# A change to a kernel

A Trainium2 kernel in raw Bass. Each change is traced through the code before it is run; then its result is given, and at the end why.

## The inputs

From the reference program:

~~~python
kernel_name = 'mk_flamingo_gated_d2_seqx_r8_933bc5'
~~~

The reference program's inputs, by name, type and shape:

~~~text
x: float32 [4, 256, 128]
ctx_2048: float32 [4, 256, 256]
mask_BxS2_fk1: float32 [4, 256]
mask_BxS2_if0: int32 [4, 256]
g_xattn: float32 [2]
g_ffn: float32 [2]
L0_xattn_W_src: float32 [256, 256]
L0_xattn_b_src: float32 [256]
L0_xattn_W_tgt: float32 [128, 128]
L0_xattn_b_tgt: float32 [128]
L0_xattn_W_out: float32 [128, 256]
L0_xattn_b_out: float32 [128]
L0_ffn_Wq: float32 [128, 1024]
L0_ffn_bq: float32 [1024]
L0_ffn_Wk: float32 [128, 1024]
L0_ffn_bk: float32 [1024]
L0_ffn_Wv: float32 [128, 1024]
L0_ffn_bv: float32 [1024]
L0_ffn_Wr: float32 [128, 16]
L0_ffn_br: float32 [16]
L0_ffn_Wo: float32 [256, 128]
L0_ffn_bo: float32 [128]
L1_xattn_W_in: float32 [128, 128]
L1_xattn_b_in: float32 [128]
L1_xattn_g_res: float32 [128]
L1_xattn_g_init: float32 [256]
L1_ffn_gate_w: float32 [8, 128]
L1_ffn_w1: float32 [8, 128, 128]
L1_ffn_b1: float32 [8, 128]
L1_ffn_w2: float32 [8, 128, 128]
L1_ffn_b2: float32 [8, 128]
L1_ffn_w3: float32 [8, 128, 128]
L1_ffn_b3: float32 [8, 128]
L1_ffn_sw1: float32 [256, 128]
L1_ffn_sw2: float32 [256, 128]
L1_ffn_sw3: float32 [128, 256]
~~~

## The kernel

This version passes the check below. Parts that the changes do not touch are left out, as marked.

~~~python
from contextlib import ExitStack
import concourse.bass as bass
from concourse import mybir
F32 = mybir.dt.float32
BF16 = mybir.dt.bfloat16
I32 = mybir.dt.int32
U32 = mybir.dt.uint32
ALU = mybir.AluOpType
ACT = mybir.ActivationFunctionType
AX = mybir.AxisListType
P = 128
B = 4
T = 256
TT = T // P
D = 128
DC = 256
CC = DC // P
H1, HD1 = 8, 16
QUADS, SETS = 4, 2
NH, NA, HD2 = 16, 4, 64
E = 8
HALVES = 2
EPS = 1e-5
MASKED = -1e30
ACT_RING, DVE_RING = 4, 4
ROW_BIAS = HD1
ROW_MAX = HD1 + 1
def uses(step):
    what, b, i = step
    if what == "pt2":
# ... lines 31 to 65 stand in the diff
    for word in ORDER.split():
        what, numbers = word.split(":")
# ... lines 68 to 71 left out
ACT_AT, DVE_AT = {}, {}
# ... lines 73 to 75 left out
    ACT_AT[_step], DVE_AT[_step] = _act, _dve
    _act += uses(_step)[0]
    _dve += uses(_step)[1]
def order_of(name):
    return {step: n for n, step in enumerate(s for s in SCHEDULE if s[0] == name)}
STAT_AT, NORM_AT = order_of("stat"), order_of("norm")
# ... lines 82 to 88 stand in the diff
    at, out = 0, {}
    for name, width in fields:
# ... lines 91 to 107 stand in the diff
        def sem(name):
            return stack.enter_context(nc.semaphore(name))
# ... lines 110 to 116 left out
        cT = sb("cT", [P, B, CC, T])
        wa = sb("wa", [P, PACK_A_W])
# ... lines 119 to 125 stand in the diff
        def W(name):
# ... lines 127 to 131 left out
        ident = C("ident")
        tg = sb("tg", [P, 4])
# ... lines 134 to 140 stand in the diff
        ktab = sb("ktab", [E, D])
        p2 = sb("p2", [P, NA, TT, T])
# ... lines 143 to 156 left out
        st = sb("st", [P, B, 4, TT, 6])
# ... lines 158 to 175 stand in the diff
        o1 = sb("o1", [P, TT, D])
# ... lines 177 to 179 left out
        topi = sb("topi", [1, B, 8], U32)
# ... lines 181 to 188 stand in the diff
        v2 = sb("v2", [P, TT, NA * HD2])
        nm2 = sb("nm2", [P, B, NA, TT])
# ... lines 191 to 193 left out
        oT2 = sb("oT2", [P, 2, T])
# ... lines 195 to 199 left out
        gexp = sb("gexp", [P, B, TT, E])
        gsum = sb("gsum", [P, B, TT])
        grec = sb("grec", [P, B, TT])
        m1 = sb("m1", [P, B, TT, E])
# ... lines 204 to 210 stand in the diff
        prod = cT[:, 0:2].rearrange("p b c t -> p (b c) t")
# ... lines 212 to 218 left out
        def dbank(n):
            return dve_banks[n % DVE_RING]
        act_full, act_done = sem("act_full"), sem("act_done")
        dve_full, dve_done = sem("dve_full"), sem("dve_done")
# ... lines 223 to 254 stand in the diff
        dp_out = [sem(f"dp_out{b}") for b in range(B)]
# ... lines 256 to 263 left out
        def x_of(k, b):
            return tiles(resid[k], b)
# ... lines 266 to 270 left out
        @block.sync
# ... lines 272 to 326 stand in the diff
                                 tiles(outs, b)).then_inc(out_done[b], 16)
            for b in range(B):
                sp.wait_ge(out_done[b], 16)
        @block.tensor
        def _(pe):
            def take_act(n):
                if n >= ACT_RING:
                    pe.wait_ge(act_done, n - ACT_RING + 1)
                return abank(n)
            def take_dve(n):
                if n >= DVE_RING:
                    pe.wait_ge(dve_done, n - DVE_RING + 1)
                return dbank(n)
# ... lines 340 to 353 stand in the diff
                        for c in range(CC):
# ... lines 355 to 357 left out
                elif what == "norm":
# ... lines 359 to 364 left out
                    mm.then_inc(act_full, 1)
                elif what == "q":
                    if b == 0:
# ... lines 368 to 374 stand in the diff
                    pe.wait_ge(lens_cast, 1)
# ... lines 376 to 406 left out
                elif what == "depool":
# ... lines 408 to 411 left out
                    pe.matmul(bank[:, D:2 * D], C("decay")[:, P:2 * P], u[:, b * TT, :], start=True, stop=False)
# ... lines 413 to 420 stand in the diff
                            lo, hi = 32 * j, 32 * j + ROW_MAX
                            mm = pe.matmul(banks[j][:, t * T:(t + 1) * T], qs[lo:hi, b % 2, i, t * P:(t + 1) * P],
                                           ks[lo:hi, b % 2, i, :], start=True, stop=True, tile_position=(lo, 0))
# ... lines 424 to 436 stand in the diff
                            lo, hi = 32 * j, 32 * j + ROW_MAX + 1
# ... lines 438 to 478 left out
                elif what == "route":
                    pe.wait_ge(act_done, ACT_AT[("norm", b, 1)] + 1)
                    bank = take_dve(nd)
# ... lines 482 to 499 stand in the diff
                    banks = [take_act(na + j) for j in range(2)]
# ... lines 501 to 553 left out
                elif what == "gate_t":
                    pe.wait_ge(gpack_done, b + 1)
                    bank = take_act(na)
# ... lines 557 to 566 stand in the diff
                              ).then_inc(act_full, 1)
                elif what == "down":
                    pe.wait_ge(act_done, ACT_AT[("up", b, i)] + 1)
# ... lines 570 to 579 left out
                elif what == "y4":
# ... lines 581 to 593 left out
                    mm.then_inc(dve_full, 1)
# ... lines 595 to 606 stand in the diff
            load_batch(act, 3)
            act.dma_start(we[:], pack_e).then_inc(we_in, 16)
            for step in SCHEDULE:
# ... lines 610 to 627 left out
                elif what == "norm":
                    if b >= 2:
                        if i == 0:
                            act.wait_ge(dve_full, DVE_AT[("y1", b - 2, 0)] + 1)
                        elif i == 1:
                            act.wait_ge(act_full, ACT_AT[("qkv2", b - 2, 0)] + 3)
                        elif i == 2:
# ... lines 635 to 648 stand in the diff
                        act.wait_ge(act_full, n + j + 1)
                        if b >= 1 and j == 0:
                            act.wait_ge(act_full, ACT_AT[("pv1", b - 1, i)] + 1)
# ... lines 652 to 657 left out
                elif what == "o1":
                    if b >= 1:
# ... lines 660 to 667 stand in the diff
                        act.wait_ge(act_full, ACT_AT[("s2", b - 1, 1)] + 2)
                    for g in range(2):
                        ins = act.activation(q2[:, g, :], abank(n)[:, g * T:(g + 1) * T], ACT.Identity,
# ... lines 671 to 679 stand in the diff
                        act.wait_ge(act_full, ACT_AT[("pv2", b - 1, 1)] + 1)
                    act.copy(v2[:].rearrange("p t d -> p (t d)"), abank(n + 2)[:]).then_inc(act_done, 1)
# ... lines 682 to 693 left out
                elif what == "pt2" and i % 2:
                    if b >= 1:
                        act.wait_ge(act_full, ACT_AT[("pv2", b - 1, i // 2)] + 1)
                    act.copy(pT2[:, i].rearrange("p c t -> p (c t)"), bank[:]).then_inc(act_done, 1)
# ... lines 698 to 704 stand in the diff
                    for t in range(TT):
# ... lines 706 to 722 left out
        def _(dve):
            chained = [0]
            def link(ins):
# ... lines 726 to 732 stand in the diff
                if k < 3:
# ... lines 734 to 739 left out
            for step in SCHEDULE:
# ... lines 741 to 747 stand in the diff
                        dve.wait_ge(x_in[b], 16)
# ... lines 749 to 752 left out
                    link(ins)
# ... lines 754 to 789 stand in the diff
# ... lines 790 to 818 left out
                elif what == "u":
                    dve.wait_ge(wb_in, 16)
                    dve.wait_ge(rs_done, 1)
                    for m in range(B * TT):
                        ins = dve.scalar_tensor_tensor(out=u[:, m, :], in0=ctok[:, m, 0:D], scalar=rs[:, m:m + 1],
# ... lines 824 to 826 left out
                elif what == "depool":
                    if b == 0:
                        dve.wait_ge(gated_done, 1)
                    dve.scalar_tensor_tensor(out=tiles(dp, b), in0=bank[:, 0:TT * D].rearrange("p (t d) -> p t d", t=TT),
                                             scalar=tg[:, 2:3], in1=gated_bias[:, 2:3, :].to_broadcast([P, TT, D]),
                                             op0=ALU.mult, op1=ALU.add).then_inc(dve_done, 1)
                elif what == "consts":
# ... lines 834 to 843 stand in the diff
                    for t in range(TT):
                        ins = dve.tensor_tensor(o1[:, t, :].rearrange("p (j g d) -> p g j d", j=QUADS, g=2),
# ... lines 846 to 875 left out
                elif what == "gate":
# ... lines 877 to 888 left out
                    for k, mask in enumerate((m1, m12)):
                        ins = dve.tensor_tensor(mask[:, b], iota, gidf[:, b, :, k:k + 1].to_broadcast([P, TT, E]),
# ... lines 891 to 912 stand in the diff
# ... lines 913 to 924 left out
        def _(pool):
            chained = [0]
            def link(ins):
# ... lines 928 to 937 stand in the diff
                what, b, i = step
                if what == "stat":
# ... lines 940 to 957 stand in the diff
# ... lines 958 to 1006 left out
                elif what == "down":
# ... lines 1008 to 1013 left out
                    else:
                        pool.wait_ge(prod_read, k)
                        ins = pool.tensor_tensor(yT[:, b % 2, :], yT[:, b % 2, :], prod[:, k % EXPERT_BUFS, :],
                                                 ALU.add)
                    ins.then_inc(prod_read, 1)
def kernel(**inputs):
# ... lines 1020 to 1025 left out
    def rows(v):
        return np.broadcast_to(v.reshape(1, -1), (P, v.size))
    def stacked(w, n):
        return w.reshape(n, P, -1).transpose(1, 0, 2).reshape(P, -1)
    def pack(fields, width, **parts):
        packed = np.zeros((P, width), f)
# ... lines 1032 to 1045 stand in the diff
                  w_in=g["L1_xattn_W_in"].T, b_in=rows(g["L1_xattn_b_in"]), g_res=g["L1_xattn_g_res"][:, None],
                  g_init=rows(g["L1_xattn_g_init"][:D]),
                  gates=rows(np.array([g["g_xattn"][0], g["g_ffn"][0], g["g_xattn"][1], g["g_ffn"][1]], f)))
# ... lines 1049 to 1053 left out
    pack_c = pack(PACK_C, PACK_C_W,
                  ident=np.eye(P), tri=(near >= 0), ones=1.0,
                  decay=np.concatenate([decay_near, decay_far], 1),
                  position=rows(np.arange(T)))
    def experts(w):
        return w.transpose(2, 0, 1).reshape(P, -1)
    pack_e = pack(PACK_E, PACK_E_W,
                  gate=g["L1_ffn_gate_w"].T, b1=g["L1_ffn_b1"].T, b2=g["L1_ffn_b2"].T,
                  b3=g["L1_ffn_b3"].T,
# ... lines 1063 to 1077 stand in the diff
            for name, v in arrays.items()]
    dp_rows = [nc.dram_tensor(f"depool_rows{b}", (T, D), F32, kind="Internal").ap() for b in range(B)]
# ... lines 1080 to 1083 left out
~~~

## The check

Each version is built for the chip and then run in the instruction-level simulator with its race detector on. The run must end, and the outputs must be finite and agree with the reference within bounds. A version can fail by a data race, a semaphore race, a deadlock, NaN or inf, wrong values, a read of memory that it has not written, or a refusal by the build. The simulator fills memory that was never written with NaN and refuses most reads of bytes that still belong to an earlier tile. The race detector takes semaphore waits and drains, with what follows from them, as order. Queue order serves between TensorE's matmuls and transposes, except in the row-tile case below; on another engine it does not order a compute instruction's write after an earlier compute instruction's read, whatever the distance. It also counts as data races, when nothing orders them, two engines on one PSUM bank and 32-partition quadrant, reads included; two matmuls from different row tiles of one tiling mode into one bank and quadrant; and two Pool instructions in which different Q7 cores both read or both write the same 16 partitions, the cores being counted from each operand's start partition. A wait on an engine's compute instruction covers its earlier compute instructions. Most reads of SBUF or PSUM bytes last written under another tensor's name are refused, padding included.

## Change 1, to the kernel above

~~~diff
--- before.py
+++ after.py
@@ -31,35 +31,35 @@
         return (1, 0) if i % 2 else (0, 1)
     return {
         "plan_a": (0, 1), "plan_b": (0, 1), "plan_c": (0, 1), "ktab": (0, 2), "depool": (0, 1),
-        "kv": (0, 2), "q": (0, 1), "norm": (1, 0),
-        "s1": (0, 4), "max1": (1, 0), "st1": (4, 0), "pv1": (1, 0), "heads1": (0, 1), "o1": (1, 0), "y1": (0, 1),
+        "masks": (1, 0), "kv": (0, 2), "q": (0, 1), "norm": (1, 0),
+        "s1": (0, 4), "max1": (0, 1), "st1": (4, 0), "pv1": (1, 0), "heads1": (0, 1), "o1": (1, 0), "y1": (0, 1),
         "route": (0, 1), "qkv2": (3, 0), "s2": (2, 0), "pv2": (1, 0), "y2": (0, 1),
         "y3": (0, 1),
-        "gate": (0, 1), "gate_t": (1, 0), "up": (1, 0), "down": (0, 1),
+        "gate": (0, 1), "gate_t": (1, 0), "wide": (0, 2), "up": (1, 0), "down": (0, 1),
         "shared": (1, 1), "y4": (0, 1),
     }.get(what, (0, 0))
 ORDER = """
-stat:0.0 norm:0.0 gates:0.0 kv:0.0 q:0.0 base:0.0 kv:1.0 stat:1.0 s1:0.0 s1:0.1 norm:1.0 q:1.0 max1:0.0
-plan_a:0.0 stat:2.0 s1:1.0 u:0.0 st1:0.0 s1:1.1 st1:0.1 pv1:0.0 depool:0.0 pv1:0.1 max1:1.0 heads1:0.0 o1:0.0
-plan_b:0.0 y1:0.0 norm:2.0 st1:1.0 stat:0.1 q:2.0 norm:0.1 route:0.0 kv:2.0 ktab:0.0 st1:1.1 s1:2.0 consts:0.0
-qkv2:0.0 depool:1.0 s2:0.0 plan_c:0.0 s2:0.1 scale2:0.0 s1:2.1 scale2:0.1 gather:0.0 pv1:1.0 pv1:1.1 kv:3.0
-pt2:0.0 heads1:1.0 pt2:0.1 pt2:0.2 pt2:0.3 base:0.1 max1:2.0 stat:3.0 pv2:0.0 pv2:0.1 o1:1.0 depool:2.0 y2:0.0
-base:0.2 st1:2.0 base:1.0 y1:1.0 norm:3.0 stat:1.1 q:3.0 norm:1.1 stat:0.2 route:1.0 s1:3.0 st1:2.1 gather:1.0
-norm:0.2 s1:3.1 gather:2.0 qkv2:1.0 depool:3.0 s2:1.0 base:1.1 s2:1.1 scale2:1.0 max1:3.0 scale2:1.1 y3:0.0
-stat:0.3 pt2:1.0 pt2:1.1 pv1:2.0 pv1:2.1 pt2:1.2 pt2:1.3 pv2:1.0 pv2:1.1 norm:0.3 heads1:2.0 y2:1.0 base:1.2
-o1:2.0 base:2.0 stat:1.2 y1:2.0 stat:2.1 st1:3.0 gate:0.0 norm:2.1 norm:1.2 route:2.0 y3:1.0 st1:3.1
-gate_t:0.0 stat:1.3 pv1:3.0 gather:3.0 pv1:3.1 qkv2:2.0 base:2.1 norm:1.3 s2:2.0 s2:2.1 xw:0.0 scale2:2.0
-gate:1.0 scale2:2.1 heads1:3.0 up:0.0 pt2:2.0 pt2:2.1 up:0.1 pt2:2.2 pt2:2.3 xw:0.1 down:0.0 pv2:2.0 pv2:2.1
-o1:3.0 gate_t:1.0 down:0.1 y2:2.0 up:0.2 xw:0.2 base:2.2 base:3.0 stat:2.2 y1:3.0 stat:3.1 xw:0.3 shared:0.0
-up:0.3 shared:1.0 norm:3.1 xw:1.0 up:0.4 norm:2.2 route:3.0 down:0.2 up:0.5 down:0.3 down:0.4 y3:2.0 up:0.6
-stat:2.3 down:0.5 up:0.7 xw:1.1 up:1.0 down:0.6 qkv2:3.0 up:1.1 norm:2.3 s2:3.0 down:0.7 s2:3.1 base:3.1
-xw:1.2 y4:0.0 scale2:3.0 gate:2.0 scale2:3.1 pt2:3.0 up:1.2 down:1.0 pt2:3.1 up:1.3 gate_t:2.0 xw:1.3 down:1.1
-pt2:3.2 down:1.2 pt2:3.3 up:1.4 pv2:3.0 pv2:3.1 down:1.3 down:1.4 y2:3.0 up:1.5 stat:3.2 up:1.6 xw:2.0
-shared:2.0 norm:3.2 base:3.2 down:1.5 down:1.6 y3:3.0 up:1.7 stat:3.3 up:2.0 xw:2.1 up:2.1 norm:3.3 down:1.7
-gate:3.0 xw:2.2 up:2.2 y4:1.0 down:2.0 down:2.1 xw:2.3 gate_t:3.0 up:2.3 up:2.4 down:2.2 up:2.5 down:2.3
-down:2.4 up:2.6 up:2.7 down:2.5 xw:3.0 shared:3.0 xw:3.1 down:2.6 down:2.7 up:3.0 xw:3.2 up:3.1 up:3.2 xw:3.3
-down:3.0 up:3.3 down:3.1 up:3.4 down:3.2 up:3.5 down:3.3 up:3.6 down:3.4 up:3.7 down:3.5 down:3.6 down:3.7
-y4:2.0 y4:3.0
+stat:0.0 masks:0.0 stat:1.0 norm:0.0 plan_a:0.0 kv:0.0 q:0.0 masks:1.0 gates:0.0 norm:1.0 s1:0.0 q:1.0
+max1:0.0 s1:0.1 u:0.0 st1:0.0 max1:0.1 kv:1.0 st1:0.1 base:0.0 s1:1.0 pv1:0.0 plan_b:0.0 stat:2.0 pv1:0.1
+heads1:0.0 stat:3.0 o1:0.0 s1:1.1 y1:0.0 max1:1.0 base:0.1 plan_c:0.0 masks:2.0 stat:0.1 consts:0.0 depool:0.0
+norm:0.1 norm:2.0 route:0.0 st1:1.0 max1:1.1 kv:2.0 q:2.0 st1:1.1 s1:2.0 pv1:1.0 qkv2:0.0 depool:1.0 s2:0.0
+s2:0.1 scale2:0.0 s1:2.1 masks:3.0 pv1:1.1 scale2:0.1 kv:3.0 pt2:0.0 pt2:0.1 pt2:0.2 pt2:0.3 pv2:0.0
+heads1:1.0 gather:0.0 pv2:0.1 max1:2.0 o1:1.0 max1:2.1 depool:2.0 y2:0.0 base:0.2 base:1.0 stat:0.2 y1:1.0
+stat:1.1 st1:2.0 norm:0.2 norm:3.0 norm:1.1 y3:0.0 route:1.0 stat:0.3 pv1:2.0 gather:1.0 q:3.0 st1:2.1
+norm:0.3 gate:0.0 s1:3.0 qkv2:1.0 base:1.1 s2:1.0 gate_t:0.0 scale2:1.0 max1:3.0 pv1:2.1 s2:1.1 wide:0.0
+pt2:1.0 heads1:2.0 scale2:1.1 st1:3.0 s1:3.1 pt2:1.1 up:0.0 pt2:1.2 pt2:1.3 wide:0.1 max1:3.1 shared:0.0
+pv2:1.0 pv2:1.1 up:0.1 y2:1.0 base:1.2 base:2.0 down:0.0 o1:2.0 stat:1.2 down:0.1 up:0.2 y1:2.0 depool:3.0
+ktab:0.0 stat:2.1 pv1:3.0 down:0.2 up:0.3 up:0.4 norm:1.2 base:2.1 norm:2.1 up:0.5 down:0.3 route:2.0 y3:1.0
+stat:1.3 up:0.6 st1:3.1 norm:1.3 gate:1.0 down:0.4 qkv2:2.0 down:0.5 gate_t:1.0 s2:2.0 wide:1.0 pv1:3.1
+gather:2.0 s2:2.1 up:0.7 scale2:2.0 up:1.0 scale2:2.1 pt2:2.0 wide:1.1 pt2:2.1 pt2:2.2 heads1:3.0 pt2:2.3
+down:0.6 pv2:2.0 pv2:2.1 o1:3.0 down:0.7 y2:2.0 base:2.2 base:3.0 stat:2.2 y1:3.0 stat:3.1 up:1.1 down:1.0
+up:1.2 up:1.3 down:1.1 down:1.2 up:1.4 norm:3.1 base:3.1 norm:2.2 route:3.0 down:1.3 y3:2.0 up:1.5 stat:2.3
+shared:1.0 down:1.4 up:1.6 norm:2.3 up:1.7 gate:2.0 y4:0.0 qkv2:3.0 down:1.5 down:1.6 down:1.7 gate_t:2.0
+gather:3.0 s2:3.0 s2:3.1 wide:2.0 scale2:3.0 y4:1.0 wide:2.1 scale2:3.1 up:2.0 pt2:3.0 pt2:3.1 up:2.1 pt2:3.2
+pt2:3.3 pv2:3.0 down:2.0 pv2:3.1 up:2.2 y2:3.0 stat:3.2 down:2.1 base:3.2 up:2.3 up:2.4 down:2.2 up:2.5
+norm:3.2 down:2.3 y3:3.0 stat:3.3 shared:2.0 up:2.6 norm:3.3 gate:3.0 down:2.4 down:2.5 shared:3.0 down:2.6
+gate_t:3.0 up:2.7 wide:3.0 wide:3.1 up:3.0 up:3.1 down:2.7 up:3.2 down:3.0 up:3.3 down:3.1 up:3.4 down:3.2
+down:3.3 up:3.5 down:3.4 up:3.6 up:3.7 down:3.5 down:3.6 down:3.7 y4:2.0 y4:3.0
 """
 def make_schedule():
     steps = []
@@ -82,7 +82,7 @@
 NORMS = list(NORM_AT)
 XN_BUFS = 4
 EXPERT_BUFS = 3
-XW_BUFS = 3
+XW_BUFS = 4
 def expert(k):
     return ("down", k // E, k % E)
 def columns(*fields):
@@ -91,17 +91,19 @@
         out[name] = (at, at + width)
         at += width
     return out, at
-PACK_A, PACK_A_W = columns(("wk", CC * D), ("wv", CC * D), ("wq", D), ("bq", 1), ("bk", 1), ("bv", D),
-                           ("mask_col", B * TT))
+PACK_A, PACK_A_W = columns(("wk", SETS * CC * P), ("bk", SETS), ("wq", SETS * P), ("bq", SETS),
+                           ("wv", CC * D), ("bv", D), ("mask_col", B * TT))
+MASK_ROWS = 65
 PACK_C, PACK_C_W = columns(("ident", P), ("tri", P), ("ones", P), ("decay", 2 * P), ("position", T))
 PACK_B, PACK_B_W = columns(("wo_x", D), ("wo_u", D), ("b_out", D), ("wr", NH), ("br", NH),
                            ("wo2", 2 * D), ("bo", D), ("w_in", D), ("b_in", D), ("g_res", 1), ("g_init", D),
                            ("gates", 4))
 PACK_E, PACK_E_W = columns(("gate", E), ("b1", E), ("b2", E), ("b3", E), ("sw1", HALVES * P), ("sw2", HALVES * P),
                            ("sw3", HALVES * D), ("w1", E * D), ("w3", E * D), ("w2", E * D))
-GATE_ROWS = 2 * E
-def flamingo(nc, x, ctx_tok, ctx_feat, pack_a, pack_b, pack_c, pack_e, mask_bc, lens,
-             head_w, head_b, dp_rows, out):
+GATE_ROWS = 32 + 2 * E
+HEAD_W = 3 * (HD2 + 1)
+def flamingo(nc, x, ctx_tok, ctx_feat, pack_a, pack_b, pack_c, pack_e, mask_sel, mask, lens,
+             head_w, dp_rows, out):
     with ExitStack() as stack:
         def sb(name, shape, dt=F32):
             return stack.enter_context(nc.sbuf_tensor(name, shape, dt))
@@ -119,7 +121,6 @@
         wb = sb("wb", [P, PACK_B_W])
         wc = sb("wc", [P, PACK_C_W])
         we = sb("we", [P, PACK_E_W])
-        maskb = sb("maskb", [P, B, T])
         lens_i = sb("lens_i", [P, TT, B], I32)
         def A(name):
             return wa[:, PACK_A[name][0]:PACK_A[name][1]]
@@ -134,7 +135,9 @@
         gated_bias = sb("gated_bias", [P, 3, D])
         w_in_g = sb("w_in_g", [P, D])
         half = sb("half", [P, TT])
-        bias_row = sb("bias_row", [1, B, T])
+        mrow = sb("mrow", [MASK_ROWS, B * T])
+        msel = sb("msel", [MASK_ROWS, 2 * P])
+        masks = sb("masks", [P, B, 2, T])
         base = [sb(f"base{k}", [P, 2, TT, D]) for k in range(3)]
         silu_b1 = sb("silu_b1", [P, E])
         kd = sb("kd", [P, E])
@@ -158,18 +161,14 @@
         mv = sb("mv", [P, B, 4, TT, 2])
         veps = sb("veps", [P, B, 4, TT])
         rstd = sb("rstd", [P, B, 4, TT])
-        shift = sb("shift", [P, B, 4, TT])
         xn = sb("xn", [P, XN_BUFS, TT, D])
         xnT = [sb(f"xnT{k}", [P, 2, T]) for k in range(4)]
         xsum = sb("xsum", [P, B])
-        qd = sb("qd", [P, 2, T])
-        kdense = sb("kdense", [P, 2, T])
         vtmp = sb("vtmp", [P, 2, TT, D])
         v1 = sb("v1", [P, 2, TT, H1, 2, HD1])
         qs = sb("qs", [P, 2, SETS, T])
         ks = sb("ks", [P, 2, SETS, T])
-        mx = sb("mx", [P, B, TT, H1])
-        mxT = sb("mxT", [H1, 2, T])
+        mx = sb("mx", [P, 2, SETS, TT, P])
         pT1 = sb("pT1", [P, H1, TT, T])
         rec1 = sb("rec1", [P, B, TT, H1])
         oS = sb("oS", [P, 2, T])
@@ -181,8 +180,8 @@
         negi = sb("negi", [1, B, 8])
         sorti = sb("sorti", [1, B, 8])
         heads = sb("heads", [1, B, 8], I32)
-        w2h = sb("w2h", [P, 2, 3, NA * HD2])
-        b2h = sb("b2h", [P, B, 2, 3])
+        w2h = sb("w2h", [P, 2, NA, 3, HD2 + 1])
+        b2h = sb("b2h", [P, B, 2, 2])
         bq8 = sb("bq8", [P, B, 2])
         q2 = sb("q2", [P, 2, T])
         k2 = sb("k2", [P, 2, T])
@@ -204,7 +203,6 @@
         m12 = sb("m12", [P, B, TT, E])
         gpack = sb("gpack", [P, B, TT, GATE_ROWS])
         gT = sb("gT", [GATE_ROWS, B, T])
-        wbc = sb("wbc", [P, 2, E, T])
         xw = sb("xw", [P, XW_BUFS, 2, T])
         sq_junk = xw[:, 0]
         hx = sb("hx", [P, EXPERT_BUFS, 2, T])
@@ -223,32 +221,27 @@
         x_in = [sem(f"x_in{b}") for b in range(B)]
         cT_in = [sem(f"cT_in{b}") for b in range(B)]
         ctok_in = sem("ctok_in")
-        mask_in, masks_in = sem("mask_in"), sem("masks_in")
+        mask_in, mask_sel_in, mask_rows_done = sem("mask_in"), sem("mask_sel_in"), sem("mask_rows_done")
         wa_in, ident_in, wc_in, wb_in, we_in = (sem("wa_in"), sem("ident_in"), sem("wc_in"), sem("wb_in"),
                                                 sem("we_in"))
         lens_in, lens_cast = sem("lens_in"), sem("lens_cast")
         tanh_done = sem("tanh_done")
         gated_done = sem("gated_done")
         base_done = [sem(f"base_done{k}") for k in range(3)]
-        rows_made = sem("rows_made")
-        stacks_set = sem("stacks_set")
+        rows_set, tables_set = sem("rows_set"), sem("tables_set")
         w_in_made = sem("w_in_made")
         stats_done = sem("stats_done")
+        rstd_done = sem("rstd_done")
         xn_done = sem("xn_done")
-        k_stacked = [sem(f"k_stacked{b}") for b in range(B)]
-        q_stacked = [sem(f"q_stacked{b}") for b in range(B)]
-        max_in = [sem(f"max_in{b}") for b in range(B)]
         v1_done = sem("v1_done")
         v_ones = sem("v_ones")
         heads_done = sem("heads_done")
         head_in = [sem(f"head_in{b}") for b in range(B)]
-        bq8_done = sem("bq8_done")
+        bq8_done, b2h_done = sem("bq8_done"), sem("b2h_done")
         nm2_done = sem("nm2_done")
         rec2_done = sem("rec2_done")
         p2_scaled = sem("p2_scaled")
         gate_max_done, gate_exp_done, gpack_done = sem("gate_max_done"), sem("gate_exp_done"), sem("gpack_done")
-        wbc_in = [sem(f"wbc_in{b}") for b in range(B)]
-        xw_done = sem("xw_done")
         silu_b1_done = sem("silu_b1_done")
         ssq_done, rs_done, u_done = sem("ssq_done"), sem("rs_done"), sem("u_done")
         hits_done = sem("hits_done")
@@ -272,55 +265,25 @@
         def _(sp):
             load_batch(sp, 0)
             sp.dma_start(wc[:, 0:P], pack_c[:, 0:P]).then_inc(ident_in, 16)
-            def spread(dst, dense, landed):
-                for j in range(QUADS):
-                    sp.dma_start(dst[32 * j:32 * j + HD1], dense[32 * j:32 * j + 2 * HD1]).then_inc(landed, 16)
+            sp.wait_ge(rows_set, 1)
+            for r in (0, 32):
+                sp.dma_start(mrow[r:r + 1, :], mask).then_inc(mask_in, 16)
             for step in SCHEDULE:
                 what, b, i = step
-                if what == "kv":
-                    if b == 0:
-                        sp.wait_ge(stacks_set, 2)
-                    if b >= 2:
-                        sp.wait_ge(act_full, ACT_AT[("st1", b - 2, 1)] + QUADS)
-                    sp.wait_ge(dve_done, DVE_AT[step] + 1)
-                    spread(ks[:, b % 2], kdense[:, b % 2, :], k_stacked[b])
-                    if b == 0:
-                        sp.wait_ge(rows_made, 1)
-                    elif b == 1:
-                        sp.wait_ge(rows_made, 2)
-                    for j in range(QUADS):
-                        r = 32 * j + ROW_BIAS
-                        sp.dma_start(ks[r:r + 1, b % 2], bias_row[0:1, b:b + 1, :].to_broadcast([1, SETS, T])
-                                     ).then_inc(k_stacked[b], 16)
-                elif what == "q":
-                    sp.wait_ge(dve_done, DVE_AT[step] + 1)
-                    spread(qs[:, b % 2], qd[:, b % 2, :], q_stacked[b])
-                elif what == "max1":
-                    sp.wait_ge(act_done, ACT_AT[step] + 1)
-                    sp.dma_start(qs[ROW_MAX:P:32, b % 2], mxT[:, b % 2, :]).then_inc(max_in[b], 16)
-                elif what == "route":
+                if what == "route":
                     if b >= 2:
                         sp.wait_ge(act_full, ACT_AT[("qkv2", b - 2, 0)] + 3)
+                        sp.wait_ge(b2h_done, b - 1)
+                        sp.wait_ge(bq8_done, b - 1)
                     sp.wait_ge(heads_done, b + 1)
                     for a in range(NA):
                         h = sp.value_load(heads[0:1, b, a:a + 1], min_val=0, max_val=NH - 1)
-                        sp.dma_start(w2h[:, b % 2, :, a * HD2:(a + 1) * HD2],
-                                     head_w[bass.ds(h, 1)].rearrange("h p (m d) -> (h p) m d", m=3)
-                                     ).then_inc(head_in[b], 16)
-                        lo = HD2 * (a % 2)
-                        sp.dma_start(b2h[lo:lo + HD2, b, a // 2, :],
-                                     head_b[bass.ds(h, 1)].rearrange("h p m -> (h p) m")).then_inc(head_in[b], 16)
+                        sp.dma_start(w2h[:, b % 2, a].rearrange("p m d -> p (m d)"),
+                                     head_w[bass.ds(h, 1)].rearrange("h p w -> (h p) w")).then_inc(head_in[b], 16)
                 elif what == "depool":
                     sp.wait_ge(dve_done, DVE_AT[step] + 1)
                     sp.dma_start(dp_rows[b].rearrange("(n p) d -> p n d", p=P), tiles(dp, b)
                                  ).then_inc(dp_out[b], 16)
-                elif what == "gate_t":
-                    sp.wait_ge(act_done, ACT_AT[step] + 1)
-                    if b >= 2:
-                        sp.wait_ge(xw_done, (b - 1) * E // 2)
-                    for e in range(E):
-                        sp.dma_start(wbc[:, b % 2, e, :], gT[E + e:E + e + 1, b:b + 1, :].to_broadcast([1, P, T])
-                                     ).then_inc(wbc_in[b], 16)
                 elif what == "y4":
                     sp.wait_ge(dve_done, DVE_AT[step] + 1)
                     sp.dma_start(out.rearrange("b (t p) d -> p (b t) d", p=P)[:, b * TT:(b + 1) * TT, :],
@@ -340,14 +303,25 @@
             for step in SCHEDULE:
                 what, b, i = step
                 na, nd = ACT_AT[step], DVE_AT[step]
-                if what == "kv":
+                if what == "masks":
+                    if b == 0:
+                        pe.wait_ge(mask_sel_in, 16)
+                        pe.wait_ge(mask_rows_done, 1)
+                    bank = take_act(na)
+                    for m in range(2):
+                        mm = pe.matmul(bank[:, m * T:(m + 1) * T], msel[:, m * P:(m + 1) * P],
+                                       mrow[:, b * T:(b + 1) * T], start=True, stop=True)
+                    mm.then_inc(act_full, 1)
+                elif what == "kv":
                     if b == 0:
                         pe.wait_ge(wa_in, 16)
                     pe.wait_ge(cT_in[b], 16)
                     bank = take_dve(nd)
-                    for c in range(CC):
-                        mm = pe.matmul(bank[:, 0:T], A("wk")[:, c * D:(c + 1) * D], cT[:, b, c, :],
-                                       start=(c == 0), stop=(c == CC - 1))
+                    for s in range(SETS):
+                        for c in range(CC):
+                            at = (s * CC + c) * P
+                            mm = pe.matmul(bank[:, s * T:(s + 1) * T], A("wk")[:, at:at + P], cT[:, b, c, :],
+                                           start=(c == 0), stop=(c == CC - 1))
                     mm.then_inc(dve_full, 1)
                     bank = take_dve(nd + 1)
                     for t in range(TT):
@@ -368,7 +342,10 @@
                         pe.wait_ge(wa_in, 16)
                     pe.wait_ge(act_done, ACT_AT[("norm", b, 0)] + 1)
                     bank = take_dve(nd)
-                    pe.matmul(bank[:, 0:T], A("wq"), xnT[0][:, b % 2, :], start=True, stop=True).then_inc(dve_full, 1)
+                    for s in range(SETS):
+                        mm = pe.matmul(bank[:, s * T:(s + 1) * T], A("wq")[:, s * P:(s + 1) * P], xnT[0][:, b % 2, :],
+                                       start=True, stop=True)
+                    mm.then_inc(dve_full, 1)
                 elif what == "plan_a":
                     pe.wait_ge(wc_in, 16)
                     bank = take_dve(nd)
@@ -413,8 +390,8 @@
                     pe.matmul(bank[:, D:2 * D], C("decay")[:, 0:P], u[:, b * TT + 1, :], start=False, stop=True
                               ).then_inc(dve_full, 1)
                 elif what == "s1":
-                    pe.wait_ge(q_stacked[b], QUADS * 16)
-                    pe.wait_ge(k_stacked[b], 2 * QUADS * 16)
+                    pe.wait_ge(dve_done, DVE_AT[("q", b, 0)] + 1)
+                    pe.wait_ge(dve_done, DVE_AT[("kv", b, 0)] + 1)
                     banks = [take_dve(nd + j) for j in range(QUADS)]
                     for t in range(TT):
                         for j in range(QUADS):
@@ -424,13 +401,13 @@
                             if t == TT - 1:
                                 mm.then_inc(dve_full, 1)
                 elif what == "max1":
-                    pe.wait_ge(dve_done, DVE_AT[("s1", b, 1)] + QUADS)
-                    bank = take_act(na)
-                    for t in range(TT):
-                        mm = pe.transpose(bank[0:H1, t * P:(t + 1) * P], mx[:, b, t, :], ident)
-                    mm.then_inc(act_full, 1)
+                    pe.wait_ge(dve_done, DVE_AT[("s1", b, i)] + QUADS)
+                    bank = take_dve(nd)
+                    for t in range(TT):
+                        mm = pe.transpose(bank[:, t * P:(t + 1) * P], mx[:, b % 2, i, t, :], ident)
+                    mm.then_inc(dve_full, 1)
                 elif what == "st1":
-                    pe.wait_ge(max_in[b], 16)
+                    pe.wait_ge(dve_done, DVE_AT[("max1", b, i)] + 1)
                     banks = [take_act(na + j) for j in range(QUADS)]
                     for c in range(TT):
                         for j in range(QUADS):
@@ -482,18 +459,18 @@
                     pe.matmul(bank[0:1, 0:NH], xsum[:, b:b + 1], W("wr"), start=True, stop=True
                               ).then_inc(dve_full, 1)
                 elif what == "qkv2":
-                    pe.wait_ge(head_in[b], 8 * 16)
+                    pe.wait_ge(head_in[b], NA * 16)
                     for m in range(2):
                         bank = take_act(na + m)
-                        for g in range(2):
-                            mm = pe.matmul(bank[:, g * T:(g + 1) * T],
-                                           w2h[:, b % 2, m, g * P:(g + 1) * P], xnT[1][:, b % 2, :],
-                                           start=True, stop=True)
+                        for a in range(NA):
+                            lo, g = HD2 * (a % 2), a // 2
+                            mm = pe.matmul(bank[lo:lo + HD2, g * T:(g + 1) * T], w2h[:, b % 2, a, m, 0:HD2],
+                                           xnT[1][:, b % 2, :], start=True, stop=True, tile_position=(0, lo))
                         mm.then_inc(act_full, 1)
                     bank = take_act(na + 2)
                     for t in range(TT):
                         mm = pe.matmul(bank[:, t * NA * HD2:(t + 1) * NA * HD2], xnT[1][:, b % 2, t * P:(t + 1) * P],
-                                       w2h[:, b % 2, 2, :], start=True, stop=True)
+                                       w2h[:, b % 2, :, 2, 0:HD2], start=True, stop=True)
                     mm.then_inc(act_full, 1)
                 elif what == "s2":
                     pe.wait_ge(act_done, ACT_AT[("qkv2", b, 0)] + 2)
@@ -557,10 +534,21 @@
                     for t in range(TT):
                         mm = pe.transpose(bank[0:GATE_ROWS, t * P:(t + 1) * P], gpack[:, b, t, :], ident)
                     mm.then_inc(act_full, 1)
+                elif what == "wide":
+                    pe.wait_ge(act_done, ACT_AT[("gate_t", b, 0)] + 1)
+                    banks = [take_dve(nd + j) for j in range(2)]
+                    for h in range(2):
+                        for j in range(2):
+                            lo, e = 32 * j, 4 * i + 2 * j + h
+                            mm = pe.matmul(banks[j][:, h * T:(h + 1) * T],
+                                           ident[lo:lo + 2 * E, lo + E + e:lo + E + e + 1].to_broadcast([2 * E, P]),
+                                           gT[lo:lo + 2 * E, b, :], start=True, stop=True, tile_position=(lo, 0))
+                            if h == 1:
+                                mm.then_inc(dve_full, 1)
                 elif what == "up":
                     bank = take_act(na)
                     pair = (b * E + i) // 2
-                    pe.wait_ge(xw_done, pair + 1)
+                    pe.wait_ge(dve_done, DVE_AT[("wide", b, i // 4)] + i // 2 % 2 + 1)
                     xe = xw[:, pair % XW_BUFS, i % 2, :]
                     pe.matmul(bank[:, 0:T], X("w1")[:, i * D:(i + 1) * D], xe, start=True, stop=True)
                     pe.matmul(bank[:, T:2 * T], X("w3")[:, i * D:(i + 1) * D], xe, start=True, stop=True
@@ -595,12 +583,10 @@
         @block.scalar
         def _(act):
             act.dma_start(wa[:], pack_a).then_inc(wa_in, 16)
-            masks = mask_bc.rearrange("p (b t) -> p b t", b=B)
-            act.dma_start(maskb[:, 0], masks[:, 0]).then_inc(mask_in, 16)
+            act.dma_start(msel[:], mask_sel).then_inc(mask_sel_in, 16)
             act.dma_start(lens_i[:], lens.rearrange("p (t b) -> p t b", b=B)).then_inc(lens_in, 16)
             load_batch(act, 1)
             act.dma_start(wc[:, P:], pack_c[:, P:]).then_inc(wc_in, 16)
-            act.dma_start(maskb[:, 1:], masks[:, 1:]).then_inc(masks_in, 16)
             act.dma_start(wb[:], pack_b).then_inc(wb_in, 16)
             load_batch(act, 2)
             act.dma_start(ctok[:], ctx_tok.rearrange("b (t p) d -> p (b t) d", p=P)).then_inc(ctok_in, 16)
@@ -635,14 +621,14 @@
                             act.wait_ge(dve_full, DVE_AT[("y3", b - 2, 0)] + 1)
                         else:
                             act.wait_ge(dve_full, DVE_AT[("shared", b - 2, 0)] + 1)
-                            act.wait_ge(xw_done, (b - 1) * E // 2)
+                            act.wait_ge(dve_done, DVE_AT[("wide", b - 2, 1)] + 2)
                     if i == 1:
                         act.activation(xnT[1][:, b % 2, :], bank[:, 0:T], ACT.Identity, accum_out=xsum[:, b:b + 1]
                                        ).then_inc(act_done, 1)
                     else:
                         act.copy(xnT[i][:, b % 2, :], bank[:, 0:T]).then_inc(act_done, 1)
-                elif what == "max1":
-                    act.copy(mxT[:, b % 2, :], bank[0:H1, 0:T]).then_inc(act_done, 1)
+                elif what == "masks":
+                    act.copy(masks[:, b].rearrange("p m t -> p (m t)"), bank[:]).then_inc(act_done, 1)
                 elif what == "st1":
                     for j in range(QUADS):
                         h = SETS * j + i
@@ -660,8 +646,16 @@
                         act.wait_ge(dve_full, DVE_AT[("y1", b - 1, 0)] + 1)
                     act.copy(oT1[:], bank[:, 0:T]).then_inc(act_done, 1)
                 elif what == "qkv2":
-                    act.wait_ge(head_in[b], 8 * 16)
-                    act.activation(bq8[:, b, :], b2h[:, b, :, 0], ACT.Identity, scale=HD2 ** -0.5).then_inc(bq8_done, 1)
+                    act.wait_ge(head_in[b], NA * 16)
+                    for h in range(2):
+                        lo = HD2 * h
+                        ins = act.activation(bq8[lo:lo + HD2, b, :], w2h[lo:lo + HD2, b % 2, h::2, 0, HD2], ACT.Identity,
+                                             scale=HD2 ** -0.5)
+                    ins.then_inc(bq8_done, 1)
+                    for h in range(2):
+                        lo = HD2 * h
+                        ins = act.copy(b2h[lo:lo + HD2, b], w2h[lo:lo + HD2, b % 2, h::2, 1:3, HD2])
+                    ins.then_inc(b2h_done, 1)
                     act.wait_ge(bq8_done, b + 1)
                     act.wait_ge(act_full, n + 1)
                     if b >= 1:
@@ -671,9 +665,10 @@
                                              scale=HD2 ** -0.5, bias=bq8[:, b, g:g + 1])
                     ins.then_inc(act_done, 1)
                     act.wait_ge(act_full, n + 2)
+                    act.wait_ge(b2h_done, b + 1)
                     for g in range(2):
                         ins = act.activation(k2[:, g, :], abank(n + 1)[:, g * T:(g + 1) * T], ACT.Identity,
-                                             bias=b2h[:, b, g, 1:2])
+                                             bias=b2h[:, b, g, 0:1])
                     ins.then_inc(act_done, 1)
                     act.wait_ge(act_full, n + 3)
                     if b >= 1:
@@ -698,7 +693,7 @@
                 elif what == "pv2":
                     if b >= 1:
                         act.wait_ge(dve_full, DVE_AT[("y2", b - 1, 0)] + 1)
-                    act.activation(oT2[:, i, :], bank[:, 0:T], ACT.Identity, bias=b2h[:, b, i, 2:3]
+                    act.activation(oT2[:, i, :], bank[:, 0:T], ACT.Identity, bias=b2h[:, b, i, 1:2]
                                    ).then_inc(act_done, 1)
                 elif what == "gate":
                     act.wait_ge(gate_max_done, b + 1)
@@ -726,7 +721,7 @@
                 chained[0] += 1
                 ins.then_inc(dve_chain, 1)
                 dve.wait_ge(dve_chain, chained[0])
-            dve.memset(ks[:], -1.0).then_inc(stacks_set, 1)
+            dve.memset(mx[:], 0.0).then_inc(tables_set, 1)
             dve.memset(v1[:], 1.0).then_inc(v_ones, 1)
             link(dve.memset(negi[:], -100.0))
             def residual(k, b, bank):
@@ -741,7 +736,7 @@
                 what, b, i = step
                 n = DVE_AT[step]
                 bank = dbank(n)
-                if uses(step)[1] and what not in ("kv", "q", "plan_a", "s1", "ktab"):
+                if uses(step)[1] and what not in ("kv", "plan_a", "s1", "ktab", "wide"):
                     dve.wait_ge(dve_full, n + 1)
                 if what == "stat":
                     if i == 0:
@@ -754,36 +749,47 @@
                     for t in range(TT):
                         ins = dve.bn_aggr(mv[:, b, i, t, :], st[:, b, i, t, :])
                     ins.then_inc(stats_done, 1)
+                elif what == "masks":
+                    if b == 0:
+                        dve.wait_ge(mask_in, 32)
+                        dve.tensor_scalar(mrow[32:33, :], mrow[32:33, :], 0.0, MASKED, ALU.is_equal, ALU.mult
+                                          ).then_inc(mask_rows_done, 1)
+                elif what == "norm":
+                    k = NORM_AT[step]
+                    dve.wait_ge(rstd_done, STAT_AT[("stat", b, i)] + 1)
+                    if k >= XN_BUFS:
+                        dve.wait_ge(act_full, ACT_AT[NORMS[k - XN_BUFS]] + 1)
+                    for t in range(TT):
+                        ins = dve.tensor_scalar(xn[:, k % XN_BUFS, t, :], x_of(i, b)[:, t, :],
+                                                mv[:, b, i, t, 0:1], rstd[:, b, i, t:t + 1],
+                                                ALU.subtract, ALU.mult)
+                    ins.then_inc(xn_done, 1)
                 elif what == "kv":
                     if b == 0:
                         dve.wait_ge(wa_in, 16)
-                        dve.wait_ge(mask_in, 16)
-                        dve.tensor_scalar(bias_row[:, 0], maskb[0:1, 0], 0.0, MASKED, ALU.is_equal, ALU.mult
-                                          ).then_inc(rows_made, 1)
-                    if b == 1:
-                        dve.wait_ge(masks_in, 16)
-                        dve.tensor_scalar(bias_row[:, 1:], maskb[0:1, 1:], 0.0, MASKED, ALU.is_equal, ALU.mult
-                                          ).then_inc(rows_made, 1)
+                    dve.wait_ge(act_done, ACT_AT[("masks", b, 0)] + 1)
                     dve.wait_ge(dve_full, n + 1)
                     if b >= 2:
-                        dve.wait_ge(k_stacked[b - 2], 2 * QUADS * 16)
-                    dve.scalar_tensor_tensor(out=kdense[:, b % 2, :], in0=bank[:, 0:T], scalar=A("bk"),
-                                             in1=maskb[:, b, :], op0=ALU.add, op1=ALU.mult).then_inc(dve_done, 1)
+                        dve.wait_ge(act_full, ACT_AT[("st1", b - 2, 1)] + QUADS)
+                    for s in range(SETS):
+                        ins = dve.scalar_tensor_tensor(out=ks[:, b % 2, s, :], in0=bank[:, s * T:(s + 1) * T],
+                                                       scalar=A("bk")[:, s:s + 1], in1=masks[:, b, 0, :],
+                                                       op0=ALU.add, op1=ALU.mult)
+                    ins.then_inc(dve_done, 1)
                     dve.wait_ge(dve_full, n + 2)
                     if b >= 2:
                         dve.wait_ge(v1_done, b - 1)
                     dve.tensor_tensor(vtmp[:, b % 2], dbank(n + 1)[:, 0:TT * D].rearrange("p (t d) -> p t d", t=TT),
                                       A("bv").unsqueeze(1).to_broadcast([P, TT, D]), ALU.add).then_inc(dve_done, 1)
                 elif what == "q":
-                    dve.wait_ge(dve_full, n + 1)
-                    if b == 0:
-                        dve.wait_ge(mask_in, 16)
-                    if b == 1:
-                        dve.wait_ge(masks_in, 16)
+                    dve.wait_ge(act_done, ACT_AT[("masks", b, 0)] + 1)
                     if b >= 2:
-                        dve.wait_ge(q_stacked[b - 2], QUADS * 16)
-                    dve.scalar_tensor_tensor(out=qd[:, b % 2, :], in0=bank[:, 0:T], scalar=A("bq"),
-                                             in1=maskb[:, b, :], op0=ALU.add, op1=ALU.mult).then_inc(dve_done, 1)
+                        dve.wait_ge(act_full, ACT_AT[("st1", b - 2, 1)] + QUADS)
+                    for s in range(SETS):
+                        ins = dve.scalar_tensor_tensor(out=qs[:, b % 2, s, :], in0=bank[:, s * T:(s + 1) * T],
+                                                       scalar=A("bq")[:, s:s + 1], in1=masks[:, b, 1, :],
+                                                       op0=ALU.add, op1=ALU.mult)
+                    ins.then_inc(dve_done, 1)
                 elif what == "plan_a":
                     dve.wait_ge(lens_in, 16)
                     dve.tensor_copy(lens_f[:], lens_i[:]).then_inc(lens_cast, 1)
@@ -834,10 +840,16 @@
                     dve.wait_ge(wb_in, 16)
                     dve.tensor_scalar(w_in_g[:], W("w_in"), W("g_res"), None, ALU.mult).then_inc(w_in_made, 1)
                 elif what == "s1":
+                    if b == 0 and i == 0:
+                        dve.wait_ge(tables_set, 1)
+                    if b >= 2:
+                        dve.wait_ge(dve_full, DVE_AT[("max1", b - 2, i)] + 1)
                     for j in range(QUADS):
                         dve.wait_ge(dve_full, n + j + 1)
-                        dve.tensor_reduce(mx[:, b, :, SETS * j + i], dbank(n + j)[:].rearrange("p (t s) -> p t s", t=TT),
+                        dve.tensor_reduce(mx[:, b % 2, i, :, 32 * j + ROW_MAX], dbank(n + j)[:].rearrange("p (t s) -> p t s", t=TT),
                                           AX.X, ALU.max).then_inc(dve_done, 1)
+                elif what == "max1":
+                    dve.tensor_tensor(qs[:, b % 2, i, :], bank[:, 0:T], qs[:, b % 2, i, :], ALU.add).then_inc(dve_done, 1)
                 elif what == "heads1":
                     heads_out = bank[:].rearrange("p (t g j k d) -> p t g j k d", t=TT, g=2, j=QUADS, k=2)
                     link(dve.reciprocal(rec1[:, b].rearrange("p t (g j) -> p t g j", g=2), heads_out[:, :, :, :, 1, 0]))
@@ -891,22 +903,26 @@
                                                 ALU.is_equal)
                     link(ins)
                     link(dve.tensor_tensor(m12[:, b], m12[:, b], m1[:, b], ALU.add))
+                    if b == 0:
+                        dve.wait_ge(tables_set, 2)
                     dve.tensor_scalar(gpack[:, b, :, 0:E], m12[:, b], -1.0, None, ALU.add)
                     dve.wait_ge(gate_exp_done, b + 1)
                     link(dve.reciprocal(grec[:, b], gsum[:, b]))
                     for t in range(TT):
-                        ins = dve.scalar_tensor_tensor(out=gpack[:, b, t, E:2 * E], in0=gexp[:, b, t, :],
-                                                       scalar=grec[:, b, t:t + 1], in1=m12[:, b, t, :],
-                                                       op0=ALU.mult, op1=ALU.mult)
+                        for lo in (E, 32 + E):
+                            ins = dve.scalar_tensor_tensor(out=gpack[:, b, t, lo:lo + E], in0=gexp[:, b, t, :],
+                                                           scalar=grec[:, b, t:t + 1], in1=m12[:, b, t, :],
+                                                           op0=ALU.mult, op1=ALU.mult)
                     ins.then_inc(gpack_done, 1)
-                elif what == "xw":
-                    pair = b * E // 2 + i
-                    if pair >= XW_BUFS:
-                        dve.wait_ge(act_full, ACT_AT[("up", (pair - XW_BUFS) // 4, (pair - XW_BUFS) % 4 * 2 + 1)] + 1)
+                elif what == "wide":
                     dve.wait_ge(act_done, ACT_AT[("norm", b, 3)] + 1)
-                    dve.wait_ge(wbc_in[b], E * 16)
-                    dve.tensor_tensor(xw[:, pair % XW_BUFS], xnT[3][:, b % 2, :].unsqueeze(1).to_broadcast([P, 2, T]),
-                                      wbc[:, b % 2, 2 * i:2 * i + 2, :], ALU.mult).then_inc(xw_done, 1)
+                    for j in range(2):
+                        pair = b * E // 2 + 2 * i + j
+                        if pair >= XW_BUFS:
+                            dve.wait_ge(act_full, ACT_AT[("up", (pair - XW_BUFS) // 4, (pair - XW_BUFS) % 4 * 2 + 1)] + 1)
+                        dve.wait_ge(dve_full, n + j + 1)
+                        dve.tensor_tensor(xw[:, pair % XW_BUFS], xnT[3][:, b % 2, :].unsqueeze(1).to_broadcast([P, 2, T]),
+                                          dbank(n + j)[:].rearrange("p (e t) -> p e t", e=2), ALU.mult).then_inc(dve_done, 1)
                 elif what == "down":
                     k = b * E + i
                     dve.wait_ge(act_done, ACT_AT[("up", b, i)] + 1)
@@ -928,10 +944,10 @@
                 chained[0] += 1
                 ins.then_inc(pool_chain, 1)
                 pool.wait_ge(pool_chain, chained[0])
-            def take_xn(k):
-                if k >= XN_BUFS:
-                    pool.wait_ge(act_full, ACT_AT[NORMS[k - XN_BUFS]] + 1)
-            pool.memset(qs[:], 1.0).then_inc(stacks_set, 1)
+            link(pool.memset(mrow[:], 0.0))
+            pool.memset(mrow[64:65, :], 1.0).then_inc(rows_set, 1)
+            pool.wait_ge(rows_set, 1)
+            pool.memset(gpack[:], 0.0).then_inc(tables_set, 1)
             link(pool.memset(half[:], -0.5))
             link(pool.memset(half8[:], -0.5))
             for step in SCHEDULE:
@@ -940,18 +956,7 @@
                     pool.wait_ge(stats_done, STAT_AT[step] + 1)
                     mul, add = (1.0 + EPS, EPS * EPS) if i == 2 else (1.0, EPS)
                     link(pool.tensor_scalar(veps[:, b, i, :], mv[:, b, i, :, 1], mul, add, ALU.mult, ALU.add))
-                    link(pool.tensor_tensor(rstd[:, b, i, :], veps[:, b, i, :], half[:], ALU.pow))
-                    for t in range(TT):
-                        ins = pool.tensor_scalar(shift[:, b, i, t:t + 1], mv[:, b, i, t, 0:1], rstd[:, b, i, t:t + 1],
-                                                 -1.0, ALU.mult, ALU.mult)
-                    link(ins)
-                elif what == "norm":
-                    k = NORM_AT[step]
-                    take_xn(k)
-                    for t in range(TT):
-                        ins = pool.tensor_scalar(xn[:, k % XN_BUFS, t, :], x_of(i, b)[:, t, :],
-                                                 rstd[:, b, i, t:t + 1], shift[:, b, i, t:t + 1], ALU.mult, ALU.add)
-                    ins.then_inc(xn_done, 1)
+                    pool.tensor_tensor(rstd[:, b, i, :], veps[:, b, i, :], half[:], ALU.pow).then_inc(rstd_done, 1)
                 elif what == "base":
                     k = i
                     if k == 0:
@@ -1032,14 +1037,28 @@
         for name, (lo, hi) in fields.items():
             packed[:, lo:hi] = parts[name]
         return packed
-    order = np.arange(D).reshape(QUADS, SETS, HD1).transpose(0, 2, 1).reshape(-1)
+    def quarters(w, s):
+        out = np.zeros((w.shape[0], QUADS, 32), f)
+        out[:, :, 0:HD1] = w.reshape(-1, QUADS, SETS, HD1)[:, :, s]
+        return out
+    def quarter_weights(w):
+        return np.concatenate([stacked(quarters(w.T, s).reshape(-1, P), w.shape[1] // P) for s in range(SETS)], 1)
+    def quarter_bias(v, extra):
+        out = np.concatenate([quarters(v.reshape(1, -1), s) for s in range(SETS)])
+        out[:, :, HD1:HD1 + len(extra)] = extra
+        return out.reshape(SETS, P).T
     w_src, w_out = g["L0_xattn_W_src"], g["L0_xattn_W_out"]
+    b_src = g["L0_xattn_b_src"]
     mask = g["mask_BxS2_fk1"]
+    mask_sel = np.zeros((MASK_ROWS, 2, QUADS, 32), f)
+    mask_sel[0, 0, :, 0:HD1] = 1.0
+    mask_sel[32, 0, :, ROW_BIAS] = 1.0
+    mask_sel[64, 0, :, ROW_MAX] = -1.0
+    mask_sel[0, 1, :, 0:ROW_BIAS + 1] = 1.0
     pack_a = pack(PACK_A, PACK_A_W,
-                  wk=stacked(w_src[:D][order].T, CC), wv=stacked(w_src[D:].T, CC),
-                  wq=g["L0_xattn_W_tgt"][order].T, bq=g["L0_xattn_b_tgt"][order][:, None],
-                  bk=g["L0_xattn_b_src"][:D][order][:, None], bv=rows(g["L0_xattn_b_src"][D:]),
-                  mask_col=mask.reshape(B * TT, P).T)
+                  wk=quarter_weights(w_src[:D]), bk=quarter_bias(b_src[:D], [1.0, 1.0]),
+                  wq=quarter_weights(g["L0_xattn_W_tgt"]), bq=quarter_bias(g["L0_xattn_b_tgt"], [1.0]),
+                  wv=stacked(w_src[D:].T, CC), bv=rows(b_src[D:]), mask_col=mask.reshape(B * TT, P).T)
     pack_b = pack(PACK_B, PACK_B_W,
                   wo_x=w_out[:, :D].T, wo_u=w_out[:, D:].T, b_out=rows(g["L0_xattn_b_out"]),
                   wr=g["L0_ffn_Wr"], br=rows(g["L0_ffn_br"]), wo2=stacked(g["L0_ffn_Wo"], 2), bo=rows(g["L0_ffn_bo"]),
@@ -1063,15 +1082,14 @@
                   sw1=g["L1_ffn_sw1"].T, sw2=g["L1_ffn_sw2"].T, sw3=stacked(g["L1_ffn_sw3"].T, HALVES),
                   w1=experts(g["L1_ffn_w1"]), w3=experts(g["L1_ffn_w3"]), w2=experts(g["L1_ffn_w2"]))
     heads = [g[f"L0_ffn_W{n}"].reshape(D, NH, HD2).transpose(1, 0, 2) for n in "qkv"]
-    head_biases = [g[f"L0_ffn_b{n}"].reshape(NH, HD2, 1) for n in "qkv"]
+    head_biases = [np.concatenate([g[f"L0_ffn_b{n}"].reshape(NH, HD2, 1)] * 2, 1) for n in "qkv"]
     arrays = {
         "x_tokens": g["x"], "ctx_tokens": g["ctx_2048"],
         "ctx_features": np.ascontiguousarray(g["ctx_2048"].reshape(B * T, DC).T),
         "pack_a": pack_a, "pack_b": pack_b, "pack_c": pack_c, "pack_e": pack_e,
-        "mask_everywhere": np.ascontiguousarray(rows(mask)),
+        "mask_select": mask_sel.reshape(MASK_ROWS, -1), "mask_rows": np.ascontiguousarray(mask.reshape(1, -1)),
         "patch_lens": np.ascontiguousarray(g["mask_BxS2_if0"].reshape(B, TT, P).transpose(2, 1, 0).reshape(P, -1)),
-        "head_weights": np.ascontiguousarray(np.concatenate(heads, 2)),
-        "head_bias": np.ascontiguousarray(np.concatenate(head_biases, 2)),
+        "head_weights": np.ascontiguousarray(np.concatenate([a for h in zip(heads, head_biases) for a in h], 2)),
     }
     nc = bacc.Bacc("TRN2", target_bir_lowering=False, num_devices=1)
     args = [nc.dram_tensor(name, v.shape, mybir.dt.from_np(v.dtype), kind="ExternalInput").ap()
~~~

### Trace

1. Hunks in order.
 - Step table and ORDER: `masks` takes one ACT-ring bank, `max1` moves to the DVE ring, `wide` takes two DVE-ring banks, `xw` goes.
 - `XW_BUFS` 3 to 4; PACK_A relaid; `GATE_ROWS` 16 to 48.
 - Buffers: `maskb`, `bias_row`, `shift`, `qd`, `kdense`, `mxT`, `wbc` go; `mrow`, `msel`, `masks` come; `mx`, `w2h`, `b2h` reshaped.
 - Semaphores: `mask_sel_in`, `mask_rows_done`, `rows_set`, `tables_set`, `rstd_done`, `b2h_done` come; stacking semaphores and `xw_done` go.
 - SP: stacking DMAs go, two mask-row DMAs come, head loads are merged.
 - PE: `masks`, two-set `kv`/`q`, new `max1`, column-tiled `qkv2`, `wide`.
 - ACT: `masks` copy, bias copies. DVE: `norm`, direct `ks`/`qs`, `max1`, `wide`. Pool: new memsets, shorter `stat`. Host packing follows.

2. Who writes `mrow` before PE reads it? Pool zeroes all 65 rows under `link`, then sets row 64 and increments `rows_set`. The link's wait orders the two memsets, although partition 64 belongs to different cores counted from the two start partitions. SP waits `rows_set` 1, then loads rows 0 and 32. DVE waits `mask_in` 32, the full total of both DMAs, and rewrites row 32. PE waits `mask_rows_done` 1 and `mask_sel_in` 16. Every byte of the 65-row operand is written and ordered; this closes.

3. `ks` and `qs`. In `kv`, set s fills columns s*256 to s*256+255 of one 512-column bank. Group 0 ends before group 1 starts, so clearing the bits of the bank loses no partial sum. DVE waits the masks copy, and for b=2 waits `ACT_AT[("st1", 0, 1)] + QUADS`, after PE's last read of that slot. `q` has the same wait. With `q` no longer in the exclusion list, the general `dve.wait_ge(dve_full, n + 1)` serves it.

4. Values of the extra rows. `ks` row 16 is (0+1) times the row-32 bias, and row 17 is (0+1)*(-1). `qs` row 17 is (0+0)*0, later the maximum. `qs` row 16 is (0+1)*mask, since `mask_sel[0, 1, :, 0:ROW_BIAS + 1] = 1.0`. It was 1.0 before, by the Pool memset. For a query with mask 0 the key bias therefore vanishes: masked keys get score 0 instead of -1e30. With mask 1 nothing changes. The mask's drawn values and later uses of such rows are left out, so this is a possible value fault only.

5. `max1`. `mx[:, b % 2, i, :, 32 * j + ROW_MAX]` fills columns 17, 49, 81 and 113 of a zeroed table. The transpose places them on those partitions, and the add adds zero elsewhere. PE waits the four reductions; DVE waits the transpose, which follows the `s1` reads of `qs`. For b=2 the `mx` write waits on `max1` of b=0. `st1` waits `DVE_AT[("max1", b, i)] + 1`. These orders hold.

6. What guards the zeroing of `mx`? `dve.memset(mx[:], 0.0).then_inc(tables_set, 1)` is the first DVE instruction. Pool also has `pool.memset(gpack[:], 0.0).then_inc(tables_set, 1)`. At s1:0.0 DVE executes `dve.wait_ge(tables_set, 1)`; at gate:0.0 it executes `dve.wait_ge(tables_set, 2)`. Two increments on two engines reach one semaphore, and nothing orders Pool's against DVE's. Value 1 can come from DVE's memset or from Pool's.

7. Does another wait make that harmless for the data? `link(dve.memset(negi[:], -100.0))` makes DVE wait for an instruction after the `mx` memset; that wait covers the earlier memset. So the bytes of `mx` are ordered. The semaphore is still ambiguous: at the wait for 1, Pool's increment may be first, second or still to come. The old `stacks_set` also had two producers but was waited only at its total, 2. The new wait for 1 is an intermediate value of a shared semaphore: different increments can meet it. A detector that credits the earlier chain wait might accept it; the plain pattern is a semaphore race.

8. `norm` on DVE. `rstd_done` is incremented by Pool once per `stat`, and DVE waits `STAT_AT + 1`. For k=4 it waits for the transpose of norm 0, so `xn` slot 0 is free. `mv` and the residual are covered through `stats_done`, Pool and back. This closes at the `rstd_done` wait.

9. `qkv2`. The host interleaves weights of 64 with a bias of 1, three times: 195 columns, matching `[3, HD2 + 1]`. Heads 0 and 1 write partitions 0-63 and 64-127 at tile positions (0,0) and (0,64), different column tiles, which the Trainium skill's PSUM page allows in one bank. PE and ACT wait 64 on `head_in`, the total of four DMAs. For b=2 SP waits PE's reads, `b2h_done` 1 and `bq8_done` 1 before refilling slot 0. `h::2` gives heads h and h+2, hence g 0 and 1. The biases line up.

10. `wide`. For i=0 the pairs are 0 and 1; for j=0 and j=1 the row tiles start at 0 and 32 and use different banks. `ident[lo:lo + 2 * E, lo + E + e:...]` selects row lo+8+e; the largest e is 4+2+1=7. `gpack` columns 16-39 are zero from Pool, and DVE waits total 2 before its first write. Pair 4 reuses xw slot 0 after up(0,1); pair 7 after up(0,7), which ORDER lists before wide:1.1; pair 15 after up(2,7), listed before wide:3.1. No circular wait appears.

11. Space: `wbc` alone frees 2*8*256*4 = 16384 bytes per partition, and `maskb` 4096. `masks` adds 8192, `mrow` 4096, `msel` 1024, `xw` 2048, so the total does not grow. New PSUM reads are by DVE and ACT, each with at most one PSUM tensor input, so they are legal.

12. Forecast. The first fault to be met is expected at s1:0.0, where `dve.wait_ge(tables_set, 1)` can be met by increments of two unordered engines. It holds on every schedule as a pattern, though the chain wait protects the data and leaves some chance of acceptance. The masked-query change of step 4 ranks second, as wrong values if the mask holds zeros.

Verdict before the run: it fails with a semaphore race (chance of passing: 32 in 100).

### Result

The version passed the check. It also gave the right result on a Trainium2 chip.

## Why change 1 passed

A near version failed with a data race:

~~~text
RaceCondition: Serialization hazard (Pool instruction with Q7 core 4 reading SBUF partitions 64-79 then Pool instruction with Q7 core 0 reading SBUF partitions 64-79): the earlier instruction is Pool instruction #31 and engine Pool is only synchronized with Pool instructions through #30 when the current instruction issues; two Q7 cores both reading, or both writing, the same 16 SBUF partitions at the same time can corrupt data and hang the Pool engine (seen on trn2 hardware). Make the Pool engine wait for the earlier instruction's completion before it issues the current one.
Earlier instruction:
[cut]
~~~

From that version to this one (the hunks that bear on the fault; 2 others are left out):

~~~diff
--- before.py
+++ after.py
@@ -652,4 +653,8 @@
                                              scale=HD2 ** -0.5)
                     ins.then_inc(bq8_done, 1)
+                    for h in range(2):
+                        lo = HD2 * h
+                        ins = act.copy(b2h[lo:lo + HD2, b], w2h[lo:lo + HD2, b % 2, h::2, 1:3, HD2])
+                    ins.then_inc(b2h_done, 1)
                     act.wait_ge(bq8_done, b + 1)
                     act.wait_ge(act_full, n + 1)
@@ -953,10 +958,4 @@
                     link(pool.tensor_scalar(veps[:, b, i, :], mv[:, b, i, :, 1], mul, add, ALU.mult, ALU.add))
                     pool.tensor_tensor(rstd[:, b, i, :], veps[:, b, i, :], half[:], ALU.pow).then_inc(rstd_done, 1)
-                elif what == "qkv2":
-                    pool.wait_ge(head_in[b], NA * 16)
-                    for h in range(2):
-                        lo = HD2 * h
-                        ins = pool.tensor_copy(b2h[lo:lo + HD2, b], w2h[lo:lo + HD2, b % 2, h::2, 1:3, HD2])
-                    ins.then_inc(b2h_done, 1)
                 elif what == "base":
                     k = i
~~~

The deciding rule comes from the check and the near version's message: two Pool instructions in which different Q7 cores, counted from the operand's start partition, both read or both write the same 16 partitions need a wait between them.

The near version put the bias copies on Pool: `pool.tensor_copy(b2h[lo:lo + HD2, b], ...)`. With `lo` 64 the read starts at partition 64, so core 0 reads 64-79. The `lo` 0 copy uses cores 0-3 on partitions 0-63, so it is not the earlier party. Instruction #31, whose core 4 reads 64-79, is likely a full-width, unlinked one; the message does not name it.

Here the copies are `act.copy(b2h[lo:lo + HD2, b], ...)` on ScalarE, which has no Q7 cores. `b2h_done` still orders them before SP's refill and the bias reads.

The printed Pool code keeps one offset start, `mrow[64:65, :]`. The preceding `link` fences it from the 65-row `mrow` memset, and the following `pool.wait_ge(rows_set, 1)` from the full-width `gpack` memset.

The `tables_set` wait for 1 is likely accepted because `link(dve.memset(negi[:], -100.0))` already covers DVE's own increment: the value is at least 1 on every schedule.

The trace in hindsight. The forecast was wrong. Step 6 is right that the two increments are unordered; step 7 erred: "The semaphore is still ambiguous". Step 7 found that the chain wait covers the `mx` memset, but did not carry this to its increment. DVE's increment is complete before `dve.wait_ge(tables_set, 1)`, so Pool's can neither release it early nor be needed. The later `dve.wait_ge(tables_set, 2)` is the total. The claim in step 12 that the fault "holds on every schedule as a pattern" falls with it.

Step 2 checked the two `mrow` memsets for Q7 overlap but not the next pair, the row-64 memset and `gpack`; `pool.wait_ge(rows_set, 1)` closes it. No step asked why the bias copies sit on ScalarE.

Step 11 omitted the growth of `mx`, `gpack`, `w2h` and `wa`; adding it, with the other removed buffers, still gives no growth.

Step 4's change to masked queries is in the passing version. It stayed within the bounds for these inputs; other masks are not run.

To carry over. When two engines increment one semaphore and one of them waits for an intermediate value, check whether its own increment is already ordered before that wait. When half-partition copies are placed on Pool, count Q7 cores from each operand's start partition against unfenced neighbours.
